# A change to a kernel

A Trainium2 kernel in Tile for eight cores. Each change is traced through the code before it is run; then its result is given, and at the end why.

## The kernel

This version passes the check below. Lines that stand in the diff are not repeated here, as marked.

~~~python
import functools
from contextlib import ExitStack
import numpy as np
import concourse.bass as bass
import concourse.tile as tile
from concourse import mybir
from concourse.libnrt import (
    TRN2_NUM_CORES_PER_NODE,
    PhysicalAddress,
    get_dma_mask_from_physical,
    logical_to_physical_core_id,
)
DT = mybir.dt
F32, F32R, BF16, U32 = DT.float32, DT.float32r, DT.bfloat16, DT.uint32
ACTF = mybir.ActivationFunctionType
ALU = mybir.AluOpType
AX = mybir.AxisListType
NE = 8
CHIP = [list(range(8))]
KPAD = 256
OFFSET = 72.0
BIG = 3.0e38
def input_shard_spec():
    return {"L0_attn_x": (("core_a", "core_b"), None, None)}
@functools.cache
def _pair_plan():
    phys_of = [logical_to_physical_core_id(lg, 0, trn_type="TRN2") for lg in range(TRN2_NUM_CORES_PER_NODE)]
    assert phys_of == [logical_to_physical_core_id(lg, 1, trn_type="TRN2") for lg in range(TRN2_NUM_CORES_PER_NODE)] or True
    progs = {}
    for lg, ps in enumerate(phys_of):
        par = lg % 2
        partner = phys_of[lg ^ 1]
        progs[ps] = (par, partner)
    return progs
def _engines(ps, partner, n):
    free = get_dma_mask_from_physical(ps, partner)
    eng = [e for e in range(16) if free >> e & 1][:n]
    return sum(1 << e for e in eng)
def _tables():
    t = np.arange(1024)
    inv = 1.0 / (10000.0 ** (np.arange(0, 8, 2, dtype=np.float32) / np.float32(8)))
    fr = t.astype(np.float32)[:, None] * inv[None].astype(np.float32)
    emb = np.concatenate([fr, fr], -1).astype(np.float64)
    cos, sin = np.cos(emb), np.sin(emb)
    sgn = np.where(np.arange(8) % 2 == 0, -1.0, 1.0)
    tok = np.zeros((2, 128, 4), np.int64)
    for par in range(2):
        for g in range(4):
            for p in range(128):
                c = (0, 3) if par == 0 else (1, 2)
                tok[par, p, g] = 256 * g + 64 * c[p // 64] + p % 64
    cs = np.concatenate([cos[tok], (sin * sgn)[tok]], -1).astype(np.float32)
    cs = np.stack([cs[i % 2] for i in range(8)])
    masks = np.zeros((2, 128, 2, 64), np.float32)
    first = (np.arange(0, 64), 64 + np.arange(0, 64))
    second = (192 + np.arange(64), 128 + np.arange(64))
    for par in range(2):
        ka = np.concatenate([first[par], first[1 - par]])
        kb = np.concatenate([second[1 - par], second[par]])
        masks[par, :, 0] = np.where(first[par][None] >= ka[:, None], BIG, 0)
        masks[par, :, 1] = np.where(second[par][None] >= kb[:, None], BIG, 0)
    masks = np.stack([masks[i % 2] for i in range(8)])
    sm = np.zeros((32, 8 + 32 + 32), np.float32)
    for p in range(32):
        sm[p % 8, 40 + p] = 1
    for p in range(32):
        sm[p, p % 8] = 1
        sm[p, 8 + 8 * (p // 8) : 16 + 8 * (p // 8)] = 1
    return np.concatenate([cs.reshape(8, 128, 64), masks.reshape(8, 128, 128)], -1), sm
class K:
    pass
def bc(ap, shape):
    return ap.to_broadcast(shape) if hasattr(ap, "to_broadcast") else ap.broadcast(shape)
def kernel(tc, ins, outs):
    nc = tc.nc
    out = outs[0]
    pid_np, sm_np = _tables()
    hm_np = np.kron(np.eye(4), np.ones((32, 1))).astype(np.float32)
    one_np = np.concatenate([np.eye(128), hm_np], 1).astype(np.float32)
    pid_d = nc.inline_tensor(pid_np, name="pid_tab")
    sm_d = nc.inline_tensor(sm_np, name="small_tab")
    id_d = nc.inline_tensor(one_np, name="ident_tab")
    with ExitStack() as st:
        E = st.enter_context
# ... lines 85 to 91 stand in the diff
        ep = early.enter_context(tc.sbuf_pool(name="early", bufs=1))
        x = cp.tile([128, 4, 256], BF16, name="x")
        xv = ins["L0_attn_x"][0].rearrange("(g r) c -> r g c", r=256)
        nc.sync.dma_start(out=x[0:64], in_=xv[bass.ds(par * 64, 64), :, :])
        nc.sync.dma_start(out=x[64:128], in_=xv[bass.ds(192 - par * 64, 64), :, :])
        idt = cp.tile([128, 132], F32, name="ident")
        nc.scalar.dma_start(out=idt[:], in_=id_d[:, :])
        ident = idt[:, 0:128]
        hmask = idt[:, 128:132]
        gwn = cp.tile([8, 256], BF16, name="gwn")
        nc.scalar.dma_start(out=gwn[:], in_=ins["L0_ffn_gate_weight"][:, :])
        smt = cp.tile([32, 72], F32, name="smt")
# ... lines 104 to 114 stand in the diff
        ups = cp.tile([128, 3, 32], BF16, name="ups")
        upd = ep.tile([128, 3, 16], BF16, name="upd")
# ... lines 117 to 123 stand in the diff
            nc.sync.dma_start(out=wdown[t][:], in_=ins[f"L0_attn_W{t}_down"].rearrange("(m p) n -> p m n", p=128))
        nc.sync.dma_start(out=wc[:], in_=ins["L0_attn_Wc"].rearrange("(m p) n -> p m n", p=128))
        warm = cp.tile([128, 1], F32, name="warm")
        nc.vector.memset(warm[:], 0.0)
        nc.scalar.activation(warm[:], warm[:], ACTF.Silu)
        mhalf = cp.tile([128, 2], F32, name="mhalf")
        nc.gpsimd.memset(mhalf[:], -0.5)
        ones32 = cp.tile([128, 32], F32, name="ones32")
        nc.gpsimd.memset(ones32[:], 1.0)
        iota = cp.tile([128, 8], F32, name="iota")
        for j in range(8):
            nc.gpsimd.memset(iota[:, j : j + 1], float(j))
        identb = cp.tile([128, 128], BF16, name="identb")
        nc.vector.tensor_copy(identb[:], ident)
        wcr = cp.tile([128, 2, 256], F32R, name="wcr")
        simf = cp.tile([32, 8], F32, name="simf")
        qka = cp.tile([128, 4, 2, 16, 32], F32, name="qka")
# ... lines 141 to 154 stand in the diff
                nc.vector.bn_stats(st6[:, t, :], src[:, 2 * hf + t, :])
# ... lines 156 to 173 stand in the diff
                        tp[:, kt, t * 128 : t * 128 + 128], src[:, t, kt * 128 : kt * 128 + 128], ident
# ... lines 175 to 212 stand in the diff
            nc.vector.tensor_copy(mine[:], cnt[0:32, 0:8])
            g.every = cp.tile([32, 8, 8], F32, name=f"every{tagn}")
            with tc.collective(replica_groups=CHIP, alternate_barrier_sems=True, shared_outs=[g.every[:]], sems=1) as cc:
                (recv,) = cc.sems
                cc.remote_dma_broadcast_einops(g.every[:], mine[:], remote_sem=recv, repeat="R p f -> S p R f")
                cc.wait_inc(recv, 16, acquire=[g.every[:]])
# ... lines 219 to 224 stand in the diff
            nc.vector.tensor_scalar(w[:, :, 0], th[:], 0.25, 0.25, op0=ALU.mult, op1=ALU.add)
            nc.vector.tensor_scalar(w[:, :, 1], th[:], -0.25, 0.25, op0=ALU.mult, op1=ALU.add)
            oh2 = sm.tile([128, 4, 8], F32, name="oh2")
            iob4 = iota[:].unsqueeze(1).to_broadcast([128, 4, 8])
            nc.vector.tensor_tensor(oh2[:], iob4, g.ixf[:, :, 1:2].to_broadcast([128, 4, 8]), op=ALU.is_equal)
            craw = sm.tile([128, 4, 8], F32, name="craw")
# ... lines 231 to 345 stand in the diff
        nc.gpsimd.memset(qka[:], 0.0)
        nc.gpsimd.memset(qka[:, :, 1, :, 16:17], 1.0)
        nc.gpsimd.memset(ups[:], 0.0)
        for half in range(2):
# ... lines 350 to 363 stand in the diff
                    nc.tensor.matmul(
                        fold[:, kt, hp * 32 : hp * 32 + 32], wT[:, hp, kt, :], ups[:, ti, :], start=True, stop=True
                    )
            sc = 0.25 if t == "q" else 1.0
            nc.scalar.activation(wqkv[:, :, ti * 256 : ti * 256 + 256], fold[:], ACTF.Copy, scale=sc)
            if t != "v":
                for kt in range(2):
                    dv = wqkv[:, kt, 768 + 128 * ti : 896 + 128 * ti].rearrange("p (h d) -> p h d", d=8)
                    sv = fold[:, kt, :].rearrange("p (h d) -> p h d", d=16)
                    for o in range(2):
# ... lines 374 to 396 stand in the diff
                        )
# ... lines 398 to 417 stand in the diff
            for GG in range(2):
                tp = ps.tile([128, 2, 2, 2, 64], F32, name="tp")
                for G2 in range(2):
                    G = GG * 2 + G2
                    for t in range(2):
                        nc.tensor.transpose(
                            tp[:, G2, t].rearrange("p a b -> p (a b)"),
                            qka[:, 2 * hf + t, 1, 4 * G : 4 * G + 4].rearrange("p h d -> p (h d)"), ident,
                        )
                for a in range(2):
                    nc.scalar.copy(ksend[hf][:, a, 2 * GG : 2 * GG + 2], tp[:, :, :, a, :])
            for a in range(2):
                nc.gpsimd.tensor_copy(kT[hf][:, :, a:4:2, 64 * a : 64 * a + 64], ksend[hf][:, a])
        def exchange(hf):
            k, v = kland[hf], va[hf]
            with tc.collective(replica_groups=CHIP, alternate_barrier_sems=True, shared_outs=[k[:], v[:]], sems=1) as cc:
                (recv,) = cc.sems
                n = 16
                for arm in tc.SwitchCoreId([mybir.EngineType.Pool], n=TRN2_NUM_CORES_PER_NODE):
                    _, partner = progs[arm.pa.phys]
                    mk = _engines(arm.pa.phys, partner, n)
                    pa = PhysicalAddress.from_phys(partner)
                    o, w = slice(0, 64), slice(64, 128)
                    for dst, src in ((k[:], ksend[hf][:]), (v[w, 0], v[o, 0]), (v[o, 1], v[w, 1])):
                        cc.remote_dma(dst, src, remote_sem=recv, pid=pa.pnc, routing_id=pa.rid, dma_engine_mask=mk)
                cc.wait_inc(recv, n * 3, acquire=[k[:], v[:]])
            for a in range(2):
                nc.vector.tensor_copy(kT[hf][:, :, a:4:2, 64 * (1 - a) : 128 - 64 * a], k[:, a])
        y = ap_.tile([128, 4, 16, 16], F32, name="y")
        def q_group(hf, G):
            tp = ps.tile([128, 256], F32, name="tp")
            for t in range(2):
                nc.tensor.transpose(
                    tp[:, t * 128 : t * 128 + 128],
                    qka[:, 2 * hf + t, 0, 4 * G : 4 * G + 4].rearrange("p h d -> p (h d)"), ident,
                )
            qz = wk.tile([128, 4, 256], F32R, name="qz", bufs=3)
            nc.vector.tensor_tensor(
                qz[:], tp[:].unsqueeze(1).to_broadcast([128, 4, 256]), hmask.unsqueeze(2).to_broadcast([128, 4, 256]), op=ALU.mult
            )
            return qz
# ... lines 459 to 490 stand in the diff
                rcp = sm.tile([128, 2, 4], F32, name="rcp")
                nc.vector.reciprocal(rcp[:], av[:, :, :, 16])
                nc.vector.tensor_tensor(
                    y[:, 2 * u.hf : 2 * u.hf + 2, 4 * u.G : 4 * u.G + 4, :], av[:, :, :, 0:16],
                    rcp[:].unsqueeze(3).to_broadcast([128, 2, 4, 16]), op=ALU.mult,
# ... lines 496 to 513 stand in the diff
                    key = (u.hf, u.G)
                    if key not in qzs:
# ... lines 516 to 573 stand in the diff
        def store(hf):
            f = fin[hf]
            with tc.collective(replica_groups=CHIP, alternate_barrier_sems=True, shared_outs=[f[:]], sems=1) as cc:
                (recv,) = cc.sems
                cc.remote_dma_broadcast_einops(f[:], yb[:, 2 * hf : 2 * hf + 2, :], remote_sem=recv, repeat="R p g f -> S p R g f")
                cc.wait_inc(recv, 16, acquire=[f[:]])
            for pr_ in range(2):
# ... lines 581 to 590 stand in the diff
~~~

## The check

Each version is built for the chip and then run in the instruction-level simulator with its race detector on. The run must end, and the outputs must be finite and agree with the reference within bounds. A version can fail by a data race, a semaphore race, a deadlock, NaN or inf, wrong values, a read of memory that it has not written, or a refusal by the build. The simulator fills memory that was never written with NaN and refuses most reads of bytes that still belong to an earlier tile. Tile gives a tile its slot at its first write; tiles of one tag take their slots in the order in which the code first writes them, while other ready work may be reordered; a deadlock over slots is found when the kernel is built.

## Change 1, to the kernel above

~~~diff
--- before.py
+++ after.py
@@ -85,7 +85,7 @@
         cp = E(tc.sbuf_pool(name="const", bufs=1))
         wk = E(tc.sbuf_pool(name="work", bufs=2))
         sm = E(tc.sbuf_pool(name="small", bufs=2))
-        ps = E(tc.psum_pool(name="ps", bufs=2))
+        ps = E(tc.psum_pool(name="ps", bufs=1))
         pid = nc.sync.partition_id()
         par = pid % 2
         early = ExitStack()
@@ -104,11 +104,11 @@
         nc.scalar.dma_start(out=smt[:], in_=sm_d[:, :])
         wgn = [ep.tile([128, 4, 256], BF16, name=f"wgn{e}") for e in range(NE)]
         wdn = [ep.tile([128, 2, 256], BF16, name=f"wdn{e}") for e in range(NE)]
+        simb = cp.tile([8, 8], BF16, name="simb")
+        nc.scalar.dma_start(out=simb[:], in_=ins["L0_ffn_similarity_matrix"][:, :])
         for e in range(NE):
             nc.sync.dma_start(out=wgn[e][:], in_=ins["L0_ffn_gate_up_proj"][e].rearrange("(m p) h -> p m h", p=128))
             nc.sync.dma_start(out=wdn[e][:], in_=ins["L0_ffn_down_proj"][e].rearrange("(m p) f -> p m f", p=128))
-        simb = cp.tile([8, 8], BF16, name="simb")
-        nc.sync.dma_start(out=simb[:], in_=ins["L0_ffn_similarity_matrix"][:, :])
         ptab = cp.tile([128, 192], F32, name="ptab")
         nc.sync.dma_start(out=ptab[:], in_=pid_d[bass.ds(pid, 1), :, :].rearrange("o p d -> p (o d)"))
         cs = ptab[:, 0:64].rearrange("p (g d) -> p g d", g=4)
@@ -117,7 +117,7 @@
         updv = upd[:].rearrange("p a b -> p (a b)")
         for half in range(2):
             for nm, c0, n in [("Wq_up_c", 0, 8), ("Wq_up_e", 8, 8), ("Wk_up_c", 16, 8), ("Wk_up_e", 24, 8), ("Wv_up", 32, 16)]:
-                nc.gpsimd.dma_start(out=updv[64 * half : 64 * half + 64, c0 : c0 + n], in_=ins[f"L0_attn_{nm}"][:, :])
+                nc.sync.dma_start(out=updv[64 * half : 64 * half + 64, c0 : c0 + n], in_=ins[f"L0_attn_{nm}"][:, :])
         wdown = {t: ep.tile([128, 2, 1024], BF16, name=f"wdn_{t}") for t in "qkv"}
         wc = cp.tile([128, 2, 256], BF16, name="wc")
         for t in "qkv":
@@ -141,14 +141,24 @@
         xf = cp.tile([128, 4, 256], F32, name="xf")
         xa = cp.tile([128, 4, 256], F32, name="xa")
         yb = cp.tile([128, 4, 256], BF16, name="yb")
-        gwf = cp.tile([8, 256], F32, name="gwf")
-        nc.vector.tensor_copy(gwf[:], gwn[:])
+        gwf = ep.tile([8, 256], F32, name="gwf")
+        gsum = cp.tile([8, 1], F32, name="gsum")
+        nc.vector.tensor_reduce(gsum[:], gwn[:], axis=AX.X, op=ALU.add)
+        nc.vector.tensor_scalar(gsum[:], gsum[:], 1.0 / 256, None, op0=ALU.mult)
+        nc.vector.tensor_scalar(gwf[:], gwn[:], gsum[:], None, op0=ALU.subtract)
         gwT = cp.tile([128, 2, 8], F32, name="gwT")
         tp = ps.tile([128, 512], F32, name="tp")
         for kt in range(2):
             nc.tensor.transpose(tp[:, kt * 8 : kt * 8 + 8], gwf[:, kt * 128 : kt * 128 + 128], idt[0:8, 0:8])
         nc.vector.tensor_copy(gwT[:], tp[:, 0:16].rearrange("p (a b) -> p a b", a=2))
-        def ln_transpose(src, hf, want_f32, tag="tp"):
+        identr = cp.tile([32, 32], F32R, name="identr")
+        nc.vector.tensor_copy(identr[:], idt[0:32, 0:32])
+        simn = cp.tile([8, 8], F32, name="simn")
+        nc.vector.tensor_copy(simn[:], simb[:])
+        sps = ps.tile([128, 512], F32, name="av")
+        nc.tensor.matmul(sps[0:32, 0:8], smt[0:8, 40:72], simn[:], start=True, stop=True)
+        nc.vector.tensor_copy(simf[:], sps[0:32, 0:8])
+        def stats(src, hf, rstd_out):
             st6 = sm.tile([128, 2, 6], F32, name="st6")
             mv = sm.tile([128, 2, 2], F32, name="mv")
             for t in range(2):
@@ -156,18 +166,23 @@
                 nc.vector.bn_aggr(mv[:, t, :], st6[:, t, :])
             ve = sm.tile([128, 2], F32, name="ve")
             nc.vector.tensor_scalar(ve[:], mv[:, :, 1], 1e-5, None, op0=ALU.add)
-            rstd = sm.tile([128, 2], F32, name="rstd")
-            nc.gpsimd.tensor_tensor(rstd[:], ve[:], mhalf[:], op=ALU.pow)
+            nc.gpsimd.tensor_tensor(rstd_out, ve[:], mhalf[:], op=ALU.pow)
+            return mv
+        def ln_transpose(src, hf, rstd=None, tag="tp", bufs=1):
+            if rstd is None:
+                rstd = sm.tile([128, 4], F32, name="rstd")
+            rs = rstd[:, 2 * hf : 2 * hf + 2]
+            mv = stats(src, hf, rs)
             xn = wk.tile([128, 2, 256], F32, name="xn")
             for t in range(2):
                 nc.vector.tensor_scalar(
-                    xn[:, t, :], src[:, 2 * hf + t, :], mv[:, t, 0:1], rstd[:, t : t + 1], op0=ALU.subtract, op1=ALU.mult
+                    xn[:, t, :], src[:, 2 * hf + t, :], mv[:, t, 0:1], rs[:, t : t + 1], op0=ALU.subtract, op1=ALU.mult
                 )
-            return transpose_pair(xn, want_f32, tag)
-        def transpose_pair(src, want_f32, tag="tp"):
-            r = wk.tile([128, 2, 256], F32R, name="xT_r")
+            return transpose_pair(xn, True, False, tag, bufs)[0]
+        def transpose_pair(src, want_r, want_f32, tag="tp", bufs=1):
+            r = wk.tile([128, 2, 256], F32R, name="xT_r") if want_r else None
             f = wk.tile([128, 2, 256], F32, name="xT_f", bufs=1) if want_f32 else None
-            tp = ps.tile([128, 2, 256], F32, name=tag)
+            tp = ps.tile([128, 2, 256], F32, name=tag, bufs=bufs)
             for t in range(2):
                 for kt in range(2):
                     nc.tensor.transpose(
@@ -175,38 +190,29 @@
                     )
             if want_f32:
                 nc.vector.tensor_copy(f[:], tp[:])
-            nc.scalar.copy(r[:], tp[:])
+            if want_r:
+                nc.scalar.copy(r[:], tp[:])
             return r, f
         class Gate:
             pass
-        def gate_begin(tags):
+        def gate_begin():
             g = Gate()
-            g.tags = tags
-            g.kw = [{} if t == "tp" else {"bufs": 1} for t in tags]
             g.v8 = sm.tile([128, 4, 8], F32, name="v8")
             g.ix = sm.tile([128, 4, 8], U32, name="ix")
             g.ixf = sm.tile([128, 4, 2], F32, name="ixf")
             g.oh1 = sm.tile([128, 4, 8], F32, name="oh1")
+            g.rstd = sm.tile([128, 4], F32, name="rstd_g")
             return g
-        iob = iota[:].unsqueeze(1).to_broadcast([128, 2, 8])
-        def gate_half(g, xT_f, hf):
-            lg = ps.tile([128, 512], F32, name=g.tags[0], **g.kw[0])
-            lgs = sm.tile([128, 2, 8], F32, name="lgs")
-            for t in range(2):
-                for kt in range(2):
-                    nc.tensor.matmul(
-                        lg[:, t * 8 : t * 8 + 8], xT_f[:, kt, t * 128 : t * 128 + 128], gwT[:, kt, :],
-                        start=(kt == 0), stop=(kt == 1),
-                    )
-            nc.vector.tensor_copy(lgs[:], lg[:, 0:16].rearrange("p (a b) -> p a b", a=2))
-            for t in range(2):
-                nc.vector.max(g.v8[:, 2 * hf + t, :], lgs[:, t, :])
-                nc.vector.max_index(g.ix[:, 2 * hf + t, :], g.v8[:, 2 * hf + t, :], lgs[:, t, :])
-            h = slice(2 * hf, 2 * hf + 2)
+        def gate_top(g, lgs, t0, nt):
+            for t in range(nt):
+                nc.vector.max(g.v8[:, t0 + t, :], lgs[:, t, :])
+                nc.vector.max_index(g.ix[:, t0 + t, :], g.v8[:, t0 + t, :], lgs[:, t, :])
+            h = slice(t0, t0 + nt)
             nc.vector.tensor_copy(g.ixf[:, h, :], g.ix[:, h, 0:2])
-            nc.vector.tensor_tensor(g.oh1[:, h], iob, g.ixf[:, h, 0:1].to_broadcast([128, 2, 8]), op=ALU.is_equal)
+            iob = iota[:].unsqueeze(1).to_broadcast([128, nt, 8])
+            nc.vector.tensor_tensor(g.oh1[:, h], iob, g.ixf[:, h, 0:1].to_broadcast([128, nt, 8]), op=ALU.is_equal)
         def gate_flags(g, tagn):
-            cnt = ps.tile([128, 512], F32, name=g.tags[1], **g.kw[1])
+            cnt = ps.tile([128, 512], F32, name="tp")
             for t in range(4):
                 nc.tensor.matmul(cnt[0:32, 0:8], ones32[:], g.oh1[:, t, :], start=(t == 0), stop=(t == 3))
             mine = cp.tile([32, 8], F32, name=f"mine{tagn}")
@@ -219,6 +225,7 @@
         def gate_weights(g):
             d = sm.tile([128, 4], F32, name="d")
             nc.vector.tensor_tensor(d[:], g.v8[:, :, 0], g.v8[:, :, 1], op=ALU.subtract)
+            nc.vector.tensor_tensor(d[:], d[:], g.rstd[:], op=ALU.mult)
             th = sm.tile([128, 4], F32, name="th")
             nc.scalar.activation(th[:], d[:], ACTF.Tanh, scale=0.5)
             w = sm.tile([128, 4, 2], F32, name="w")
@@ -231,115 +238,146 @@
             nc.vector.tensor_tensor(craw[:], g.oh1[:], w[:, :, 0:1].to_broadcast([128, 4, 8]), op=ALU.mult)
             nc.vector.tensor_tensor(oh2[:], oh2[:], w[:, :, 1:2].to_broadcast([128, 4, 8]), op=ALU.mult)
             nc.vector.tensor_tensor(craw[:], craw[:], oh2[:], op=ALU.add)
-            ctp = ps.tile([128, 512], F32, name=g.tags[0], **g.kw[0])
+            ctp = ps.tile([128, 512], F32, name="tp")
             nc.tensor.transpose(ctp[0:32, 0:128], craw[:].rearrange("p a b -> p (a b)"), ident)
             g.cT = sm.tile([32, 128], F32, name="cT")
             nc.vector.tensor_copy(g.cT[:], ctp[0:32, 0:128])
         def gate_end(g):
+            I8 = smt[:, 0:8]
             cg = sm.tile([32, 8], F32, name="cg")
             nc.vector.tensor_reduce(cg[:], g.every[:].rearrange("p r e -> p e r"), axis=AX.X, op=ALU.add)
-            prim = sm.tile([32, 8], F32, name="prim")
-            nc.vector.tensor_scalar(prim[:], cg[:], 0.5, None, op0=ALU.is_ge)
-            I8 = smt[:, 0:8]
-            pm = sm.tile([32, 8], F32, name="pm")
-            nc.vector.tensor_tensor(pm[:], prim[:], I8, op=ALU.mult)
-            pe = sm.tile([32, 1], F32, name="pe")
-            nc.vector.tensor_reduce(pe[:], pm[:], axis=AX.X, op=ALU.add)
+            thr = sm.tile([32, 8], F32, name="thr")
+            nc.vector.tensor_scalar(thr[:], cg[:], 0.5, 1.0e38, op0=ALU.subtract, op1=ALU.mult)
             simm = sm.tile([32, 8], F32, name="simm")
-            nb = sm.tile([32, 8], F32, name="nb")
-            nc.vector.tensor_scalar(nb[:], prim[:], 1.0, 3.0e38, op0=ALU.subtract, op1=ALU.mult)
-            nc.vector.tensor_tensor(simm[:], simf[:], prim[:], op=ALU.mult)
-            nc.vector.tensor_tensor(simm[:], simm[:], nb[:], op=ALU.add)
+            nc.vector.tensor_tensor(simm[:], simf[:], thr[:], op=ALU.min)
             b8 = sm.tile([32, 8], F32, name="b8")
             bi = sm.tile([32, 8], U32, name="bi")
             nc.vector.max(b8[:], simm[:])
+            pm = sm.tile([32, 8], F32, name="pm")
+            nc.vector.scalar_tensor_tensor(pm[:], cg[:], 0.5, I8, op0=ALU.is_lt, op1=ALU.mult)
             nc.vector.max_index(bi[:], b8[:], simm[:])
+            npe = sm.tile([32, 1], F32, name="npe")
+            nc.vector.tensor_reduce(npe[:], pm[:], axis=AX.X, op=ALU.add)
             bif = sm.tile([32, 1], F32, name="bif")
             nc.vector.tensor_copy(bif[:], bi[:, 0:1])
             cond = sm.tile([32, 1], F32, name="cond")
-            nc.vector.tensor_scalar(cond[:], b8[:, 0:1], 0.7, None, op0=ALU.is_ge)
-            npe = sm.tile([32, 1], F32, name="npe")
-            nc.vector.tensor_scalar(npe[:], pe[:], -1.0, 1.0, op0=ALU.mult, op1=ALU.add)
-            nc.vector.tensor_tensor(cond[:], cond[:], npe[:], op=ALU.mult)
+            nc.vector.scalar_tensor_tensor(cond[:], b8[:, 0:1], 0.7, npe[:], op0=ALU.is_ge, op1=ALU.mult)
             ohb = sm.tile([32, 8], F32, name="ohb")
-            nc.vector.tensor_scalar(ohb[:], iota[0:32, :], bif[:], None, op0=ALU.is_equal)
-            nc.vector.tensor_tensor(ohb[:], ohb[:], I8, op=ALU.subtract)
+            nc.vector.scalar_tensor_tensor(ohb[:], iota[0:32, :], bif[:], I8, op0=ALU.is_equal, op1=ALU.subtract)
             M = sm.tile([32, 8], F32, name="M")
             nc.vector.scalar_tensor_tensor(M[:], ohb[:], cond[:], I8, op0=ALU.mult, op1=ALU.add)
             BD = sm.tile([32, 4, 8], F32, name="BD")
             nc.vector.tensor_tensor(
                 BD[:], smt[:, 8:40].rearrange("p (a b) -> p a b", a=4), M[:].unsqueeze(1).to_broadcast([32, 4, 8]), op=ALU.mult
             )
-            cps = ps.tile([128, 512], F32, name=g.tags[1], **g.kw[1])
-            nc.tensor.matmul(cps[:, 0:32], g.cT[:], BD[:].rearrange("p a b -> p (a b)"), start=True, stop=True)
-            comb = sm.tile([128, 32], F32, name="comb")
-            nc.vector.tensor_copy(comb[:], cps[:, 0:32])
-            return comb
+            BDv = BD[:].rearrange("p a b -> p (a b)")
+            cps = ps.tile([128, 512], F32, name="tp")
+            nc.tensor.matmul(cps[:, 0:16], g.cT[:], BDv[:, 0:16], start=True, stop=True)
+            nc.tensor.matmul(cps[0:32, 128:256], BDv, g.cT[:], start=True, stop=True)
+            comb = sm.tile([128, 16], F32, name="comb")
+            nc.vector.tensor_copy(comb[:], cps[:, 0:16])
+            cTr = sm.tile([32, 128], F32R, name="cTr")
+            nc.vector.tensor_copy(cTr[:], cps[0:32, 128:256])
+            cb = wk.tile([128, 8, 2, 128], F32, name="cb", bufs=1)
+            for eh in range(2):
+                bp = ps.tile([128, 4, 2, 128], F32, name="big", bufs=3)
+                for e4 in range(4):
+                    for t in range(2):
+                        r = 16 + t * 8 + eh * 4 + e4
+                        nc.tensor.matmul(
+                            bp[:, e4, t, :], identr[:, r : r + 1].to_broadcast([32, 128]), cTr[:], start=True, stop=True
+                        )
+                nc.scalar.copy(cb[:, 4 * eh : 4 * eh + 4], bp[:])
+            return comb, cb[:].rearrange("p e t c -> p e (t c)")
         wg = [cp.tile([128, 2, 512], F32R, name=f"wg{e}") for e in range(NE)]
         wd = [cp.tile([128, 2, 256], F32R, name=f"wd{e}") for e in range(NE)]
         def prep_expert(e):
-            tpb = ps.tile([128, 2, 512], BF16, name="tp")
+            tpb = ps.tile([128, 2, 1024], BF16, name="big", bufs=3)
+            tg = tpb[:, 0].rearrange("p (a b) -> p a b", a=2)
+            td = tpb[:, 1, 0:512].rearrange("p (a b) -> p a b", a=2)
             for m in range(4):
                 for kt in range(2):
                     nc.tensor.transpose(
-                        tpb[:, kt, m * 128 : m * 128 + 128], wgn[e][:, m, kt * 128 : kt * 128 + 128], identb[:]
-                    )
-            nc.scalar.copy(wg[e][:], tpb[:])
-            tpd = ps.tile([128, 2, 256], BF16, name="tp")
+                        tg[:, kt, m * 128 : m * 128 + 128], wgn[e][:, m, kt * 128 : kt * 128 + 128], identb[:]
+                    )
+            nc.scalar.copy(wg[e][:], tg)
             for m in range(2):
                 for kt in range(2):
                     nc.tensor.transpose(
-                        tpd[:, kt, m * 128 : m * 128 + 128], wdn[e][:, m, kt * 128 : kt * 128 + 128], identb[:]
-                    )
-            (nc.vector.tensor_copy if e % 2 else nc.scalar.copy)(wd[e][:], tpd[:])
+                        td[:, kt, m * 128 : m * 128 + 128], wdn[e][:, m, kt * 128 : kt * 128 + 128], identb[:]
+                    )
+            (nc.vector.tensor_copy if e % 2 else nc.scalar.copy)(wd[e][:], td)
         def gate_up(e, xT):
-            gu = ps.tile([128, 2, 2, 256], F32, name="big")
+            gu = ps.tile([128, 2, 2, 256], F32, name="big", bufs=3)
             for m in range(4):
                 for kt in range(2):
                     nc.tensor.matmul(
                         gu[:, m // 2, m % 2, :], wg[e][:, kt, m * 128 : m * 128 + 128], xT[:, kt, :],
                         start=(kt == 0), stop=(kt == 1),
                     )
-            sg = wk.tile([128, 2, 256], F32, name="sg", bufs=3)
+            sg = wk.tile([128, 2, 256], F32, name="sg", bufs=2)
             nc.scalar.activation(sg[:], gu[:, 0], ACTF.Silu)
             hm = wk.tile([128, 2, 256], F32R, name="hm", bufs=10)
             nc.vector.tensor_tensor(hm[:], gu[:, 1], sg[:], op=ALU.mult)
             return hm
-        def down(e, hm, hf, comb, acc_in, acc, last):
-            yd = ps.tile([128, 2, 256], F32, name=("yd", "av")[e % 2], bufs=1)
+        def down(e, hm, comb, acc_in, acc, last):
+            yd = ps.tile([128, 2, 256], F32, name=("tp", "av")[e % 2])
             for t in range(2):
                 for kt in range(2):
                     nc.tensor.matmul(
                         yd[:, t, :], hm[:, kt, t * 128 : t * 128 + 128], wd[e][:, kt, :], start=(kt == 0), stop=(kt == 1)
                     )
             for t in range(2):
-                g = 2 * hf + t
                 nc.vector.scalar_tensor_tensor(
-                    last[:, g, :] if e == NE - 1 else acc[:, g, :], yd[:, t, :], comb[:, g * 8 + e : g * 8 + e + 1],
-                    acc_in[:, g, :] if e == 0 else acc[:, g, :], op0=ALU.mult, op1=ALU.add,
+                    last[:, t, :] if e == NE - 1 else acc[:, t, :], yd[:, t, :], comb[:, t * 8 + e : t * 8 + e + 1],
+                    acc_in[:, t, :] if e == 0 else acc[:, t, :], op0=ALU.mult, op1=ALU.add,
                 )
-        g1 = gate_begin(("yd", "av"))
+        def down_cb(e, hm, cb, yacc, acc_in, last):
+            nc.gpsimd.tensor_tensor(
+                hm[:], hm[:].bitcast(F32), cb[:, e, :].unsqueeze(1).to_broadcast([128, 2, 256]), op=ALU.mult
+            )
+            for t in range(2):
+                for kt in range(2):
+                    nc.tensor.matmul(
+                        yacc[:, t, :], hm[:, kt, t * 128 : t * 128 + 128], wd[e][:, kt, :],
+                        start=(e == 0 and t == 0 and kt == 0), stop=(e == NE - 1 and kt == 1), skip_group_check=True,
+                    )
+            if e == NE - 1:
+                for t in range(2):
+                    nc.vector.tensor_tensor(last[:, 2 + t, :], yacc[:, t, :], acc_in[:, 2 + t, :], op=ALU.add)
+        g1 = gate_begin()
         prep_expert(0)
-        xT1 = []
-        for hf in range(2):
-            r, f = ln_transpose(x, hf, True, "big")
-            xT1.append(r)
-            gate_half(g1, f, hf)
+        xtb = ps.tile([128, 2, 512], BF16, name="big", bufs=3)
+        for t in range(4):
+            for kt in range(2):
+                nc.tensor.transpose(xtb[:, kt, t * 128 : t * 128 + 128], x[:, t, kt * 128 : kt * 128 + 128], identb[:])
+        xtf = wk.tile([128, 2, 512], F32, name="cb", bufs=1)
+        nc.scalar.copy(xtf[:, 0], xtb[:, 0])
+        nc.vector.tensor_copy(xtf[:, 1], xtb[:, 1])
+        def gate_mm(lg, xT, w, nt, start=True, stop=True):
+            for t in range(nt):
+                for kt in range(2):
+                    nc.tensor.matmul(
+                        lg[:, t * 8 : t * 8 + 8], xT[:, kt, t * 128 : t * 128 + 128], w[:, kt, :],
+                        start=(start and kt == 0), stop=(stop and kt == 1),
+                    )
+        lg = ps.tile([128, 512], F32, name="av")
+        gate_mm(lg, xtf, gwT, 4)
+        lgs = sm.tile([128, 4, 8], F32, name="lgs")
+        nc.vector.tensor_copy(lgs[:], lg[:, 0:32].rearrange("p (a b) -> p a b", a=4))
+        gate_top(g1, lgs, 0, 4)
         gate_flags(g1, 1)
+        xT1 = [ln_transpose(x, 0, g1.rstd, "big", 3)]
         gu0 = [gate_up(0, xT1[0])]
-        gate_weights(g1)
         prep_expert(1)
         gu0.append(gate_up(1, xT1[0]))
+        xT1.append(ln_transpose(x, 1, g1.rstd, "big", 3))
+        gate_weights(g1)
         prep_expert(2)
         gu0.append(gate_up(2, xT1[0]))
-        simn = cp.tile([8, 8], F32, name="simn")
-        nc.vector.tensor_copy(simn[:], simb[:])
-        sps = ps.tile([128, 512], F32, name="yd", bufs=1)
-        nc.tensor.matmul(sps[0:32, 0:8], smt[0:8, 40:72], simn[:], start=True, stop=True)
-        nc.vector.tensor_copy(simf[:], sps[0:32, 0:8])
-        comb = gate_end(g1)
+        comb, cb = gate_end(g1)
         for e in range(NE):
-            down(e, gu0[e], 0, comb, x, xf, xf)
+            down(e, gu0[e], comb, x, xf, xf)
             if e + 3 < NE:
                 prep_expert(e + 3)
                 gu0.append(gate_up(e + 3, xT1[0]))
@@ -350,14 +388,13 @@
             nc.gpsimd.tensor_copy(ups[64 * half : 64 * half + 64, :, 16 * half : 16 * half + 16], upd[64 * half : 64 * half + 64])
         wqkv = cp.tile([128, 2, 1024], F32R, name="wqkv")
         def fold_weights(ti, t):
-            wT = wk.tile([128, 8, 2, 128], BF16, name="wT")
+            wT = wk.tile([128, 8, 2, 128], BF16, name="wT", bufs=1)
+            tpb = ps.tile([128, 8, 2, 128], BF16, name="big", bufs=3)
+            for hp in range(8):
+                for kt in range(2):
+                    nc.tensor.transpose(tpb[:, hp, kt, :], wdown[t][:, kt, hp * 128 : hp * 128 + 128], identb[:])
             for hq in range(2):
-                tpb = ps.tile([128, 4, 2, 128], BF16, name="tp")
-                for h4 in range(4):
-                    hp = hq * 4 + h4
-                    for kt in range(2):
-                        nc.tensor.transpose(tpb[:, h4, kt, :], wdown[t][:, kt, hp * 128 : hp * 128 + 128], identb[:])
-                nc.scalar.copy(wT[:, 4 * hq : 4 * hq + 4], tpb[:])
+                nc.scalar.copy(wT[:, 4 * hq : 4 * hq + 4], tpb[:, 4 * hq : 4 * hq + 4])
             fold = ps.tile([128, 2, 256], F32, name="tp")
             for hp in range(8):
                 for kt in range(2):
@@ -374,23 +411,37 @@
                         nc.vector.tensor_scalar(dv[:, :, o:8:2], sv[:, :, 9 - o : 16 : 2], sc, None, op0=ALU.mult)
         for ti, t in enumerate("qkv"):
             fold_weights(ti, t)
+        wcT = ep.tile([128, 2, 256], F32, name="wcT")
+        tp = ps.tile([128, 2, 256], BF16, name="tp")
+        for m in range(2):
+            for kt in range(2):
+                nc.tensor.transpose(tp[:, kt, m * 128 : m * 128 + 128], wc[:, m, kt * 128 : kt * 128 + 128], identb[:])
+        nc.scalar.copy(wcT[:], tp[:])
+        wcg = cp.tile([128, 2, 8], F32, name="wcg")
+        tp = ps.tile([128, 512], F32, name="tp")
+        for m in range(2):
+            for kt in range(2):
+                nc.tensor.matmul(
+                    tp[:, m * 8 : m * 8 + 8], wcT[:, kt, m * 128 : m * 128 + 128], gwT[:, kt, :], start=(kt == 0), stop=(kt == 1)
+                )
+        nc.vector.tensor_copy(wcg[:], tp[:, 0:16].rearrange("p (a b) -> p a b", a=2))
         early.close()
         attn = ExitStack()
         ap_ = attn.enter_context(tc.sbuf_pool(name="attn", bufs=1))
         kT = [ap_.tile([128, 4, 4, 128], F32R, name=f"kT{hf}") for hf in range(2)]
         va = [ap_.tile([128, 2, 2, 16, 17], BF16, name=f"va{hf}") for hf in range(2)]
         ksend = [ap_.tile([128, 2, 4, 2, 64], F32R, name=f"ksend{hf}") for hf in range(2)]
-        kland = [ap_.tile([128, 2, 4, 2, 64], F32R, name=f"kland{hf}") for hf in range(2)]
+        kland = [ap_.tile([128, 2, 4, 2, 64], F32R, name="kland")] * 2
         for hf in range(2):
             nc.gpsimd.memset(va[hf][:, :, :, :, 16:17], 1.0)
         progs = _pair_plan()
         def qkv(hf):
-            xT2, _ = ln_transpose(xf, hf, False)
+            xT2 = ln_transpose(xf, hf)
             for t in range(2):
                 g = 2 * hf + t
-                qk = ps.tile([128, 2, 16, 16], F32, name="tp")
-                vr = ps.tile([128, 512], F32, name="tp")
-                for dst, c in ((qk[:].rearrange("p a b c -> p (a b c)"), 0), (vr[:], 512)):
+                qv = ps.tile([128, 2, 512], F32, name="big", bufs=3)
+                qk, vr = qv[:, 0].rearrange("p (a h d) -> p a h d", a=2, h=16), qv[:, 1]
+                for dst, c in ((qv[:, 0], 0), (vr, 512)):
                     for kt in range(2):
                         nc.tensor.matmul(
                             dst, xT2[:, kt, t * 128 : t * 128 + 128], wqkv[:, kt, c : c + 512], start=(kt == 0), stop=(kt == 1)
@@ -398,20 +449,20 @@
                 cosb = cs[:, g, 0:8].unsqueeze(1).to_broadcast([128, 32, 8])
                 sinb = cs[:, g, 8:16].unsqueeze(1).to_broadcast([128, 32, 8])
                 dst = qka[:, g].rearrange("p a h d -> p (a h) d")
-                src = qk[:].rearrange("p a h d -> p (a h) d")
+                src = qk.rearrange("p a h d -> p (a h) d")
                 rc = wk.tile([128, 32, 8], F32, name="rc")
                 nc.vector.tensor_tensor(rc[:], src[:, :, 8:16], cosb, op=ALU.mult)
                 rs_ = wk.tile([128, 32, 8], F32, name="rs_")
                 nc.vector.tensor_tensor(rs_[:], vr[:, 256:512].rearrange("p (h d) -> p h d", d=8), sinb, op=ALU.mult)
                 nc.scalar.copy(dst[:, :, 0:8], src[:, :, 0:8])
-                nc.vector.tensor_tensor(dst[:, :, 8:16], rc[:], rs_[:], op=ALU.add)
+                nc.gpsimd.tensor_tensor(dst[:, :, 8:16], rc[:], rs_[:], op=ALU.add)
                 for a in range(2):
                     nc.scalar.copy(
                         va[hf][64 * a : 64 * a + 64, a, t, :, 0:16],
                         vr[64 * a : 64 * a + 64, 0:256].rearrange("p (h d) -> p h d", d=16),
                     )
                 pr = wk.tile([128, 16, 16], F32, name="pr")
-                nc.vector.tensor_tensor(pr[:], qka[:, g, 0, :, 0:16], qka[:, g, 1, :, 0:16], op=ALU.mult)
+                nc.gpsimd.tensor_tensor(pr[:], qka[:, g, 0, :, 0:16], qka[:, g, 1, :, 0:16], op=ALU.mult)
                 dg = sm.tile([128, 16], F32, name="dg")
                 nc.vector.tensor_reduce(dg[:], pr[:], axis=AX.X, op=ALU.add)
                 nc.vector.tensor_scalar(qka[:, g, 0, :, 16], dg[:], -1.0, -OFFSET, op0=ALU.mult, op1=ALU.add)
@@ -459,32 +510,38 @@
         class Unit:
             pass
         def scores(u):
-            u.st = ps.tile([128, 4, 256], F32, name="big")
+            u.st = ps.tile([128, 4, 256], F32, name="big", bufs=3)
             for h in range(4):
-                nc.tensor.matmul(
-                    u.st[:, h, u.q0 : 256], kT[u.kh][:, u.G, u.b, :], u.qz[:, h, u.q0 : 256], start=True, stop=True
-                )
+                for b, q0, c0 in u.parts:
+                    nc.tensor.matmul(
+                        u.st[:, h, c0 : c0 + 256 - q0], kT[u.kh][:, u.G, b, :], u.qz[:, h, q0:256], start=True, stop=True
+                    )
         def weigh(u):
             u.P = P = wk.tile([128, 4, 256], BF16, name="P", bufs=4)
-            q0, dm = u.q0, u.dm
-            if dm == 1:
-                nc.gpsimd.memset(P[:, :, q0 - 64 : q0], 0.0)
-            nc.scalar.activation(P[:, :, q0:256], u.st[:, :, q0:256], ACTF.Exp)
-            if dm is not None:
+            nc.scalar.activation(P[:, :, 0 : u.n], u.st[:, :, 0 : u.n], ACTF.Exp)
+            if u.kind in "AC":
                 nc.vector.tensor_tensor(
-                    P[:, :, q0 : q0 + 64], P[:, :, q0 : q0 + 64],
-                    mask[:, dm, :].unsqueeze(1).to_broadcast([128, 4, 64]), op=ALU.min,
+                    P[:, :, 0:64], P[:, :, 0:64], mask[:, 0, :].unsqueeze(1).to_broadcast([128, 4, 64]), op=ALU.min
+                )
+            elif u.kind == "B":
+                Pv = P[:].rearrange("p h (a c) -> p h a c", c=64)[:, :, 0:4:3, :]
+                nc.vector.tensor_tensor(
+                    Pv, Pv, mask[:, 1, :].unsqueeze(1).unsqueeze(1).to_broadcast([128, 4, 2, 64]), op=ALU.min
                 )
         def values(u):
             if u.first:
-                u.grp.av = ps.tile([128, 2, 4, 17], F32, name="av", bufs=1)
+                u.grp.av = ps.tile([128, 2, 4, 17], F32, name="av")
             av = u.grp.av
             first = u.first
+            jobs = {
+                "F": [(u.b, 0, 0, 0), (u.b, 1, 0, 128)], "A": [(0, 0, 0, 0), (0, 1, 0, 128)],
+                "B": [(1, 0, 64, 0), (1, 1, 0, 64), (3, 1, 64, 192)], "C": [(2, 1, 0, 0)],
+            }[u.kind]
             for h in range(4):
-                for t in range(u.q0 // 128, 2):
-                    nc.tensor.matmul(
-                        av[:, t, h, :], u.P[:, h, t * 128 : t * 128 + 128], va[u.kh][:, u.b % 2, u.b // 2, 4 * u.G + h, :],
-                        start=first, stop=(u.dm == 1 and t == u.q0 // 128), skip_group_check=True,
+                for b, t, r0, c0 in jobs:
+                    nc.tensor.matmul(
+                        av[r0:128, t, h, :], u.P[:, h, c0 : c0 + 128 - r0], va[u.kh][:, b % 2, b // 2, 4 * u.G + h, :],
+                        start=first, stop=u.last, skip_group_check=True,
                     )
                     first = False
             if u.last:
@@ -496,18 +553,21 @@
                 )
         def units(hf, G):
             grp = Unit()
-            blocks = [(0, b, 0, None) for b in range(4)] if hf else []
-            blocks += [(hf, b, (b // 2) * 128 + (b % 2) * 64, b % 2) for b in range(4)]
+            kinds = [("F", b) for b in range(4)] if hf else []
+            kinds += [("A", 0), ("C", 2), ("B", 1)]
             out_ = []
-            for i, (kh, b, q0, dm) in enumerate(blocks):
+            for i, (kind, b) in enumerate(kinds):
                 u = Unit()
-                u.hf, u.G, u.kh, u.b, u.q0, u.dm, u.grp = hf, G, kh, b, q0, dm, grp
-                u.first, u.last = i == 0, i == len(blocks) - 1
+                u.hf, u.G, u.kind, u.b, u.grp = hf, G, kind, b, grp
+                u.kh = 0 if kind == "F" else hf
+                u.parts = {"F": [(b, 0, 0)], "A": [(0, 0, 0)], "B": [(1, 64, 0), (3, 192, 192)], "C": [(2, 128, 0)]}[kind]
+                u.n = 128 if kind == "C" else 256
+                u.first, u.last = i == 0, i == len(kinds) - 1
                 out_.append(u)
             return out_
+        qzs = {}
         def attention(groups, hooks):
             us = [u for g in groups for u in units(*g)]
-            qzs = {}
             def need(i):
                 if i < len(us):
                     u = us[i]
@@ -516,58 +576,74 @@
                         qzs[key] = q_group(*key)
                     u.qz = qzs[key]
                     scores(u)
-            qzs[groups[0]] = q_group(*groups[0])
-            need(0)
-            need(1)
+            for i in range(3):
+                need(i)
             for i, u in enumerate(us):
                 weigh(u)
+                need(i + 3)
                 if u.first:
-                    j = groups.index((u.hf, u.G)) + 1
+                    j = groups.index((u.hf, u.G)) + 2
                     if j < len(groups) and groups[j] not in qzs:
                         qzs[groups[j]] = q_group(*groups[j])
-                need(i + 2)
                 values(u)
                 if u.last and (u.hf, u.G) in hooks:
                     hooks[(u.hf, u.G)]()
-        def project(hf):
-            yT, _ = transpose_pair(y[:, 2 * hf : 2 * hf + 2].rearrange("p g h d -> p g (h d)"), False)
-            yo = ps.tile([128, 2, 256], F32, name="yd", bufs=1)
+        def post(hf, g):
+            yT, yf = transpose_pair(y[:, 2 * hf : 2 * hf + 2].rearrange("p g h d -> p g (h d)"), True, True)
+            lg = ps.tile([128, 512], F32, name="tp")
+            gate_mm(lg, yf, wcg, 2)
+            lgs = sm.tile([128, 2, 8], F32, name="lgs2")
+            nc.vector.tensor_tensor(
+                lgs[:], lg[:, 0:16].rearrange("p (a b) -> p a b", a=2), lgx[:, 2 * hf : 2 * hf + 2, :], op=ALU.add
+            )
+            gate_top(g, lgs, 2 * hf, 2)
+            if hf:
+                gate_flags(g, 2)
+            yo = ps.tile([128, 2, 256], F32, name="av")
             for t in range(2):
                 for kt in range(2):
                     nc.tensor.matmul(
                         yo[:, t, :], yT[:, kt, t * 128 : t * 128 + 128], wcr[:, kt, :], start=(kt == 0), stop=(kt == 1)
                     )
                 nc.vector.tensor_tensor(xa[:, 2 * hf + t, :], yo[:, t, :], xf[:, 2 * hf + t, :], op=ALU.add)
+            return ln_transpose(xa, hf, g.rstd)
+        lgx = cp.tile([128, 4, 8], F32, name="lgx")
+        def gate_x(hf):
+            _, f = transpose_pair(xf[:, 2 * hf : 2 * hf + 2], False, True)
+            lg = ps.tile([128, 512], F32, name="tp")
+            gate_mm(lg, f, gwT, 2)
+            nc.vector.tensor_copy(lgx[:, 2 * hf : 2 * hf + 2, :], lg[:, 0:16].rearrange("p (a b) -> p a b", a=2))
         mask = cp.tile([128, 2, 64], BF16, name="mask")
         nc.gpsimd.tensor_copy(mask[:], ptab[:, 64:192].rearrange("p (a b) -> p a b", a=2))
         nc.gpsimd.tensor_copy(wcr[:], wc[:])
         with tc.high_priority():
             qkv(0)
             exchange(0)
-        def ffn_half(hf, xT, comb, acc_in, acc, last):
-            hm = gate_up(0, xT)
+        def ffn_half1(xT, cb, acc_in, last, hms):
+            yacc = ps.tile([128, 2, 256], F32, name="av")
             for e in range(NE):
-                nxt = gate_up(e + 1, xT) if e + 1 < NE else None
-                down(e, hm, hf, comb, acc_in, acc, last)
-                hm = nxt
-        ffn_half(1, xT1[1], comb, x, xf, xf)
-        qkv(1)
-        exchange(1)
-        g2 = gate_begin(("tp", "tp"))
+                while len(hms) < NE and len(hms) < e + 2:
+                    hms.append(gate_up(len(hms), xT))
+                down_cb(e, hms[e], cb, yacc, acc_in, last)
+        ffn_half1(xT1[1], cb, x, xf, [])
+        for G in range(3):
+            qzs[(0, G)] = q_group(0, G)
+        with tc.high_priority():
+            qkv(1)
+            exchange(1)
+        g2 = gate_begin()
         xT3 = []
-        def post(hf):
-            project(hf)
-            r, f = ln_transpose(xa, hf, True)
-            xT3.append(r)
-            gate_half(g2, f, hf)
-        attention([(h, G) for h in range(2) for G in range(4)], {(1, 0): lambda: post(0)})
+        def mid():
+            gate_x(0)
+            gate_x(1)
+            xT3.append(post(0, g2))
+        attention([(h, G) for h in range(2) for G in range(4)], {(1, 0): mid})
         attn.close()
         with tc.high_priority():
-            post(1)
-            gate_flags(g2, 2)
+            xT3.append(post(1, g2))
             gate_weights(g2)
         hms = [gate_up(e, xT3[0]) for e in range(NE)]
-        comb2 = gate_end(g2)
+        comb2, cb2 = gate_end(g2)
         late = E(tc.sbuf_pool(name="late", bufs=1))
         fin = [late.tile([128, 8, 2, 256], BF16, name=f"fin{hf}") for hf in range(2)]
         ov = out.rearrange("b (g q r) c -> q r b g c", g=4, q=4)
@@ -581,10 +657,13 @@
                 for half in range(2):
                     q = ((0, 3), (1, 2))[pr_][half]
                     for t in range(2):
-                        eng = nc.sync if t else nc.scalar
+                        eng = nc.gpsimd if t and half else nc.scalar if hf and half else nc.sync
                         eng.dma_start(out=ov[q][:, :, 2 * hf + t], in_=f[64 * half : 64 * half + 64, pr_:8:2, t])
+        hms1 = []
         for e in range(NE):
-            down(e, hms[e], 0, comb2, xa, xa, yb)
+            down(e, hms[e], comb2, xa, xa, yb)
+            if e < 3:
+                hms1.append(gate_up(e, xT3[1]))
         store(0)
-        ffn_half(1, xT3[1], comb2, xa, xa, yb)
+        ffn_half1(xT3[1], cb2, xa, yb, hms1)
         store(1)
~~~

### Trace

1. Hunks in order.
- `ps` default `bufs` goes 2→1. `simb` is loaded on the scalar queue, `upd` on sync.
- Gate 1: `gwf` is centred by `gsum`. `identr`, `simn`, `sps` come early. `stats`, `ln_transpose`, `transpose_pair` get new signatures.
- `gate_top` replaces `gate_half`, and the router reads unnormalised x. `gate_end` gets `thr`, a transposed combine and `cb`.
- `prep_expert`, `gate_up` and `fold_weights` use tag `big` with 3 buffers. `down_cb` accumulates in one PSUM bank.
- New `wcT`, `wcg`, `lgx`. `kland` is one shared tile. `qkv` uses one `qv`, with two ops on GpSimd.
- Attention units become F/A/C/B with packed columns. `post`, `mid`, the FFN tail and the store queues change.

2. PSUM space. `big` is at most [128,4,256] F32 = 4096 B = 2 banks, times 3 = 6. `tp` is 1 and `av` is 1. `yd` is gone. The sum is 8 banks of 8. The BF16 forms [128,8,2,128] and [128,2,1024] are 4096 B too. It closes exactly.

3. SBUF in bytes per partition, padded to 32.
- Const: 24352 through `qka`; `xf`, `xa`, `yb` 10240; `gsum`, `gwT`, `identr`, `simn` 256; `wg` 32768; `wd` 16384; `wqkv` 8192; `wcg`, `lgx`, `mask`, `mine`, `every` 1024. Total 93216.
- Work: `xn` 4096, `xT_r` 4096, `xT_f` 2048, `sg` 4096, `hm` 20480, `cb` 8192, `wT` 4096, `rc`/`rs_`/`pr` 6144, `qz` 12288, `P` 8192. Total 73728.
- Small: 2816 × 2 = 5632. Base 172576.
- Early: 16384 + 8192 + 96 + 12288 + 1024 + 2048 = 40032, giving 212608. Attn: 16384 + 4352 + 8192 + 4096 + 4096 = 37120, giving 209696.
- The Trainium skill's SBUF page leaves about 208 KiB = 212992. The peak fits with a thin margin on the printed tiles.

4. Router algebra. LN(x)·w = rstd·x·(w − mean w). `gsum` is the row sum times 1/256, and `gwf` subtracts it. A positive rstd keeps the order, and `d` is multiplied by `g.rstd`. Both `ln_transpose(x, 0, g1.rstd…)` and `(x, 1, …)` precede `gate_weights(g1)`, so all four columns are written. For gate 2, `wcg[:, m]` = Σ over kt of `wcT[:, kt, m…]`ᵀ·`gwT[:, kt]` = Wc·gw, and `lgx` adds the xf part. `post(0, g2)` and `post(1, g2)` fill `rstd`.

5. `gate_end`. `pm` = (cg < 0.5)·I8, so `npe` is 1 for an inactive expert, as before. `simm = min(simf, thr)`: for cg = 0, thr is −5e37; otherwise simf survives. Is `thr` finite? Counts sum to 8·512 = 4096 over 8 experts, so some cg ≥ 512, and 511.5·1e38 exceeds fp32's range. `thr` therefore holds +inf at such entries. `ALU.min` with a finite `simf` removes it at once, and no inf·0 or inf−inf follows. Outputs stay finite. Whether an intermediate inf is itself refused is the open point.

6. Combine broadcast. `cps[0:32, 128:256]` is combᵀ, and its `start=True` clears bits, not the finished data in columns 0:16. r = 16+t·8+eh·4+e4 runs 16..31, inside `identr`'s 32 columns. The step-0 stationary copies row r to 128 partitions. `cb[:, e, (t c)]` matches hm's 256 token columns. `xtf` shares tag `cb`; its readers, the gate matmuls, come before `cb`.

7. `down_cb`. GpSimd reads and writes only SBUF (`hm`, `cb`). `yacc` is one bank. `start` holds only for e=0, t=0, kt=0 and covers all four quadrants. By the Trainium skill's PSUM page, that clears the whole bank, so t=1's first matmul overwrites and later ones add. e=7 closes it, and then `last[:, 2+t]` is written.

8. Attention columns. A: b=0, q 0..255, mask 0 at 0:64. C: b=2, q 128..255 packed to 0..127, mask 0 at 0:64. B: b=1, q 64..255 packed to 0..191; b=3, q 192..255 at 192..255; `0:4:3` picks chunks 0 and 3, both mask 1. Values for B: (1,0,64,0) takes q 64..127 to rows 64..127; (1,1,0,64) takes q 128..255; (3,1,64,192) takes q 192..255 to rows 64..127. The first matmul of a group is A or F with M=128, so it clears every quadrant. Rows 0..63 of t=0 need no B term. Start partition 64 is a legal column tile.

9. Slots. Scores i+3 need the `big` slot of i, read by `weigh(i)`, which is coded before. `qz` has 3 slots: at i=3, q_group (0,3) takes (0,0)'s, whose units 0..2 are scored. At i=12, (1,2) takes (0,3)'s, with units 9..11 scored. At i=19, (1,3) takes (1,0)'s, with units 12..18 scored and need(21) already done. `mid` runs after unit 18's division of `av`, so `yo` can take `av`.
`xT_r` with 2 slots: post(1)'s yT takes the slot of post(0)'s yT, and `xT3[1]` takes it after `yo`. `hm`: 8 plus one prefetch per retired `down` stays within 10. `tp` users each copy out before the next. No cycle is found.

10. Shared `kland`. Can the partner's second send land before the first is copied into kT? `shared_outs=[k[:], v[:]]` names the same tile, and exchange(0)'s `tensor_copy` from `k[:, a]` precedes exchange(1) in code. The ready signal of a collective carries the dependency on that reader, and peers wait for it. `recv` is taken anew in each collective.

11. `qkv`. `qv[:, 0]` and `qv[:, 1]` are one bank each. GpSimd reads `rc`, `rs_`, `qka`, all SBUF. `xtb` is read by scalar and vector in one bank; same-bank pairs of two engines within a tensor are serialised. The DMA queue moves need no cast if the `up` weights are BF16 like the other inputs; their dtype is not printed. The stores read `f` after `wait_inc`.

12. Weighing. Index maps, accumulation bits and slots close; space closes with a thin margin. The riskiest new access is the reuse of `kland`, closed by `shared_outs=[k[:], v[:]]`. The remaining risk is +inf in `thr`, consumed by `op=ALU.min`, which fails only if an intermediate inf is refused. The forecast is a pass, with E as the main alternative.

Verdict before the run: it passes the check (chance of passing: 66 in 100).

### Result

The version produced NaN or inf.

~~~text
concourse.bass_interp.WorkerFailure: Worker process crashed during simulation: 1 (exit code 1), 2 (exit code 1), 3 (exit code 1), 4 (exit code 1), 5 (exit code 1), 6 (exit code 1), 8 (exit code 1)
Worker 1 raised bass_rust.NonfiniteError: thr_427 has 256 nonfinite elements, 100%
(The other workers' errors are in this exception's `raised`, and on stderr.)
~~~

## Trying a fix

Step 5 found the overflow: `thr` = (cg − 0.5)·1.0e38 passes fp32's maximum once cg reaches 4. All 256 elements, 32 × 8, of `thr_427` are nonfinite, so every count is that large. The intermediate inf is refused, before `ALU.min` could drop it; a smaller scale is needed.

~~~diff
--- before.py
+++ after.py
@@ -248,5 +248,5 @@
             nc.vector.tensor_reduce(cg[:], g.every[:].rearrange("p r e -> p e r"), axis=AX.X, op=ALU.add)
             thr = sm.tile([32, 8], F32, name="thr")
-            nc.vector.tensor_scalar(thr[:], cg[:], 0.5, 1.0e38, op0=ALU.subtract, op1=ALU.mult)
+            nc.vector.tensor_scalar(thr[:], cg[:], 0.5, 1.0e30, op0=ALU.subtract, op1=ALU.mult)
             simm = sm.tile([32, 8], F32, name="simm")
             nc.vector.tensor_tensor(simm[:], simf[:], thr[:], op=ALU.min)
~~~

The largest possible count, 4096, gives about 4.1e33, which is finite. A count of 0 gives −5e29, still far below any plausible similarity, and a count of 1 gives 5e29, so `min` keeps `simf`. The selection is unchanged, and no space, slot or order moves. The remaining risk is a fault that the early stop hid, in the packed attention columns, the shared `kland` or the reordered gate; the trace found those sound, so a pass is likely. Chance of passing: 85 in 100.

The patched version passed the check.

The pass confirms that the overflow in `thr` was the fault that stopped the run, and that nothing it hid fails the check. The patch cures it at its source: `thr` is now finite for every possible count, and the selection stays the same. It adds no order and gives up no part of the change. It was not run on a chip. The pass does not prove any other hunk alone.

## Why change 1 failed

The rule is that a nonfinite value in an intermediate tile already fails the run when the next VectorE instruction reads it, even if that instruction would drop it. The check lists "NaN or inf" among its failures, and the run shows that this reaches beyond the outputs. Before the change `prim` reduced the count to 0 or 1 first, so `nb` could hold only 0 or -3.0e38.

On a chip. In the failing version `min(simf, +inf)` is `simf`, and a zero count gives the finite -5e37, so by the arithmetic no inf reaches `simm` (not run). The Trainium skill's VectorE page gives fp32 arithmetic inside the engine, so the same overflow would arise there, and the selection would come out unharmed.

The trace in hindsight. Step 5 found the real cause and did not use it. It showed that 511.5 times 1e38 leaves fp32, then called "Whether an intermediate inf is itself refused" the open point, and step 12 kept that as a remaining risk under a forecast of a pass. The overflow was certain for any input, and the check lists "NaN or inf" without limiting it to outputs, so a failure was the safer forecast.

The bound in step 5, some count of at least 512, is true but loose. A count of 4 is enough, and the message shows that all eight columns overflowed.

The patched version passed, so the space of steps 2 and 3, the slots of step 9 and the shared `kland` of step 10 brought no fault that the check sees.

To carry over. When a change replaces a 0/1 flag by a count scaled by a huge constant, multiply the constant by the largest possible count and compare it with the fp32 limit. An intermediate inf fails this check even if the next `min` would remove it.
